# A change to a kernel

A Trainium2 kernel in raw Bass. Each change is traced through the code before it is run; then its result is given, and at the end why.

## The inputs

From the reference program:

~~~python
kernel_name = 'mk_prb_d1_jaxref_r4_d58d8e'
_drawn_inputs = setup_inputs
def setup_inputs(seed: int=0):
    np.random.seed(seed)
    _w = jnp.asarray
    def _L0_attn_setup():
        import jax, jax.numpy as jnp
        import numpy as np
        D_MODEL = 256
        N_HEADS = 16
        D_HEAD = D_MODEL // N_HEADS
        SEQ = 1024
        BATCH = 1
        key = jax.random.key(seed)
        kx, kq, kk, kv, ko = jax.random.split(key, 5)
        scale = (1.0 / D_MODEL) ** 0.5
        return {'x': jax.random.normal(kx, (BATCH, SEQ, D_MODEL), dtype=jnp.float32), 'W_Q': jax.random.normal(kq, (D_MODEL, D_MODEL), dtype=jnp.float32) * scale, 'W_K': jax.random.normal(kk, (D_MODEL, D_MODEL), dtype=jnp.float32) * scale, 'W_V': jax.random.normal(kv, (D_MODEL, D_MODEL), dtype=jnp.float32) * scale, 'W_o': jax.random.normal(ko, (D_MODEL, D_MODEL), dtype=jnp.float32) * scale}
    _L0_attn_in = _L0_attn_setup()
    def _L0_ffn_setup():
        import jax, jax.numpy as jnp
        import numpy as np
        E = 16
        F_C = 2.0
        D = 256
        I = 4 * D
        IS = 2 * D
        B, S = (4, 256)
        key = jax.random.key(seed)
        ks = jax.random.split(key, 8)
        w = 0.02
        return {'hidden_states': jax.random.normal(ks[0], (B, S, D), dtype=jnp.float32), 'gate_w': jax.random.normal(ks[1], (E, D), dtype=jnp.float32) * w, 'Wg': jax.random.normal(ks[2], (E, I, D), dtype=jnp.float32) * w, 'Wu': jax.random.normal(ks[3], (E, I, D), dtype=jnp.float32) * w, 'Wd': jax.random.normal(ks[4], (E, D, I), dtype=jnp.float32) * w, 'Sg': jax.random.normal(ks[5], (IS, D), dtype=jnp.float32) * w, 'Su': jax.random.normal(ks[6], (IS, D), dtype=jnp.float32) * w, 'Sd': jax.random.normal(ks[7], (D, IS), dtype=jnp.float32) * w}
    _L0_ffn_in = _L0_ffn_setup()
    _d = {'L0_attn_x': _L0_attn_in['x'], 'L0_attn_W_Q': _L0_attn_in['W_Q'], 'L0_attn_W_K': _L0_attn_in['W_K'], 'L0_attn_W_V': _L0_attn_in['W_V'], 'L0_attn_W_o': _L0_attn_in['W_o'], 'L0_ffn_gate_w': _L0_ffn_in['gate_w'], 'L0_ffn_Wg': _L0_ffn_in['Wg'], 'L0_ffn_Wu': _L0_ffn_in['Wu'], 'L0_ffn_Wd': _L0_ffn_in['Wd'], 'L0_ffn_Sg': _L0_ffn_in['Sg'], 'L0_ffn_Su': _L0_ffn_in['Su'], 'L0_ffn_Sd': _L0_ffn_in['Sd']}
    _x0 = _d['L0_attn_x']
    _d['L0_attn_x'] = jax.random.normal(jax.random.fold_in(jax.random.key(seed), 1), (1, 4096, 256), dtype=_x0.dtype)
    del _x0
    return _d
def setup_inputs(seed=0):
    import zlib
    import numpy as np
    out = dict(_drawn_inputs(seed))
    spreads = {}
    factors = {'L0_ffn_gate_w': 8.0,
     'L0_ffn_Wg': 8.0,
     'L0_ffn_Wu': 8.0,
     'L0_ffn_Wd': 8.0,
     'L0_attn_W_Q': 8.0,
     'L0_attn_W_K': 8.0,
     'L0_attn_W_V': 8.0,
     'L0_attn_W_o': 8.0,
     'L0_ffn_Sg': 8.0,
     'L0_ffn_Su': 8.0,
     'L0_ffn_Sd': 8.0}
    for name, (base, spread) in spreads.items():
        noise = np.random.default_rng([zlib.crc32(name.encode()), seed]).standard_normal(out[name].shape)
        drawn = base * np.exp(spread * noise) if base else spread * noise
        out[name] = jnp.asarray(drawn.astype(out[name].dtype))
    for name, factor in factors.items():
        out[name] = (out[name] * factor).astype(out[name].dtype)
    return out
~~~

## The kernel

This version passes the check below. Parts that the changes do not touch are left out, as marked.

~~~python
import concourse.bass as bass
from concourse import mybir
from contextlib import ExitStack
F32 = mybir.dt.float32
F32R = mybir.dt.float32r
BF16 = mybir.dt.bfloat16
I32 = mybir.dt.int32
U32 = mybir.dt.uint32
ACT = mybir.ActivationFunctionType
ALU = mybir.AluOpType
AX = mybir.AxisListType
P = 128
T = 4096
D = 256
DC = D // P
H = 16
DH = D // H
# ... lines 18 to 21 left out
NT = T // P
GT = 512
NG = T // GT
TG = GT // P
VW = 32
VD = DH + 1
HG = 4
NHG = H // HG
TERMS = [(0, 0), (0, 1), (1, 0)]
KR = len(TERMS) * DH
KM = KR + 2
HALF = P // 2
TW = D + E
HIGH, LOW = 0, 1
NEG = -1e30
EPS = 1e-5
class Core:
    def __init__(self, nc, ctx):
        self.nc, self.ctx = nc, ctx
    def sb(self, name, shape, dt=F32):
        return self.ctx.enter_context(self.nc.sbuf_tensor(name, shape, dt))
    def bank(self, name, dt=F32, n=1):
        return self.ctx.enter_context(self.nc.psum_tensor(name, [P, 512 * n], dt))
    def sem(self, name):
        return self.ctx.enter_context(self.nc.semaphore(name))
class Chain:
    def __init__(self, eng, sem, per=0, i=0):
        self.eng, self.sem, self.n, self.first = eng, sem, 0, (i * per if per else 0)
        self.per = per
# ... lines 51 to 59 left out
def constants(nc, k):
    k.identf = k.sb("identf", [P, P])
    k.half = [k.sb(f"half{n}", [P, P], BF16) for n in range(2)]
    k.before = k.sb("before", [P, P], BF16)
# ... lines 64 to 68 left out
    with nc.Block() as block:
        @block.gpsimd
        def _(eng):
            fills = [(k.identf, 0.0), (k.onesf, 1.0), (k.onesb, 1.0), (k.before, 1.0)]
# ... lines 73 to 76 left out
            for buf, op, base, ch, st, fill in [
                (k.identf, ALU.not_equal, 0, 1, -1, 1.0),
# ... lines 79 to 82 left out
            for i in range(2):
                rows = slice(i * HALF, (i + 1) * HALF)
                eng.wait_ge(s, len(fills) + 2 + 6 * i)
                for n in range(2):
                    for buf, op, ch, st, fill in [
                        (k.half[n], ALU.not_equal, 1, -1, 1.0),
                        (k.maskqk[n], ALU.is_ge, 1, -1, NEG),
                        (k.maskkq[n], ALU.is_ge, -1, 1, NEG),
# ... lines 91 to 97 stand in the diff
        X = [c.sb(f"p_x{s}", [P, TG, D]) for s in range(2)]
        XN = [c.sb(f"p_xn{s}", [P, TG, D]) for s in range(2)]
        XS = [c.sb(f"p_xs{s}", [P, DC, GT]) for s in range(2)]
        WQK = c.sb("p_wqk", [P, 2, DC, D])
        WVG = c.sb("p_wvg", [P, DC, D + E])
        VP = [c.sb(f"p_v{s}", [P, TG, H, VD]) for s in range(2)]
        PTS = [c.sb(f"p_parts{s}", [P, 4, 2, GT], F32R) for s in range(2)]
# ... lines 105 to 111 left out
        pT = [c.bank(f"p_pt{n}") for n in range(2)]
        pV = [c.bank(f"p_pv{n}") for n in range(2)]
        pQ = [c.bank(f"p_pq{n}") for n in range(4)]
        s_w = c.sem("p_w")
# ... lines 116 to 128 stand in the diff
        with nc.Block() as block:
            @block.sync
            def _(eng):
                for s in range(2):
                    eng.dma_start(X[s][:, :, :], xg[s]).then_inc(s_x[s], 16)
                for n, w in enumerate((wq, wk)):
                    eng.dma_start(WQK[:, n, :, :], w.rearrange("(c p) n -> p c n", p=P)).then_inc(s_w, 16)
                eng.dma_start(WVG[:, :, 0:D], wv.rearrange("(c p) n -> p c n", p=P)).then_inc(s_w, 16)
                eng.dma_start(WVG[:, :, D:D + E], gate.rearrange("(c p) n -> p c n", p=P)).then_inc(s_w, 16)
# ... lines 138 to 140 left out
                def table(g, s):
                    wait_alone(k, eng, s_xn, g + 1)
                    eng.dma_start(tabg[g][:, :, 0:D], XN[s][:, :, :]).then_inc(s_tab[s], 16)
                def group(i, s, loads, tables):
                    g = 2 * i + s
                    wait_alone(k, eng, s_xs, 2 * (g + 1) + 2)
                    eng.dma_start(k.xt[g], XS[s][:, :, :].rearrange("p d n -> p (d n)")).then_inc(s_xst[s], 16)
                    wait_alone(k, eng, s_vev, 4 * (g + 1) + 2)
                    eng.dma_start(vdg[g], VP[s][:, :, :, :].rearrange("p k h w -> p k (h w)")).then_inc(s_vst[s], 16)
                    if loads:
                        load(g + 3, 1 - s)
                    if tables:
                        table(g + 2, s)
                    for m in range(4):
                        wait_alone(k, eng, s_lo, 4 * g + m + 1 + 4)
                        rows = slice((m % 2) * P, (m % 2 + 1) * P)
                        eng.dma_start((k.qd if m < 2 else k.kd)[rows, :, bass.ds(g * GT, GT)],
                                      PTS[s][:, m, :, :].bitcast(F32)).then_inc(s_pst[s], 16)
                table(0, 0)
                load(2, 0)
                table(1, 1)
                with eng.Fori(0, NG // 2 - 2) as i:
                    for s in range(2):
# ... lines 164 to 178 stand in the diff
                eng.wait_ge(s_shd, 16 * len(shared) + 16)
            @block.vector
            def _(eng):
                ch = Chain(eng, s_dve)
                for s in range(2):
                    ch(eng.memset(VP[s][:, :, :, :], 0.0))
                for s in range(2):
                    ch(eng.memset(VP[s][:, :, :, DH:DH + 1], 1.0))
# ... lines 187 to 217 left out
                def values(i, s):
                    g = 2 * i + s
                    eng.wait_ge(s_vst[s], 16 * i + 16)
                    for t in range(TG):
# ... lines 222 to 225 left out
                        eng.tensor_copy(VP[s][:, t, :, 0:DH],
                                        ps[:, 0:D].rearrange("p (h d) -> p h d", h=H)).then_inc(s_vev, 1)
# ... lines 228 to 235 left out
                for s in range(2):
                    eng.sem_inc(s_vst[s], 16)
                norm(0, 0)
                norm(0, 1)
                with eng.Fori(0, NG // 2 - 1) as i:
                    for s in range(2):
                        g = 2 * i + s
                        values(i, s)
                        eng.wait_ge(s_tr, g + 1)
                        eng.wait_ge(s_tab[s], 16 * i + 16)
                        norm(i + 1, s)
# ... lines 247 to 255 stand in the diff
                    eng.sem_inc(s_pst[s], 64)
                    eng.sem_inc(s_xst[s], 16)
                def root(g):
                    eng.wait_ge(s_ve, g + 1)
                    eng.activation(SD[:, :], VE[:, :], ACT.Sqrt).then_inc(s_sd, 1)
                def rows(i, s):
                    g = 2 * i + s
                    eng.wait_ge(s_tr, g + 1)
                    eng.wait_ge(s_xst[s], 16 * i + 16)
                    for d in range(DC):
                        eng.copy(XS[s][:, d, :], pT[d][:, :]).then_inc(s_xs, 1)
                def group(i, s, ahead, roots):
                    g = 2 * i + s
                    if ahead:
                        rows(i + s, 1 - s)
                    if roots:
                        root(g + 2)
                    eng.wait_ge(s_pst[s], 64 * i + 64)
# ... lines 274 to 276 left out
                root(0)
                root(1)
                rows(0, 0)
                with eng.Fori(0, NG // 2 - 1) as i:
# ... lines 281 to 288 stand in the diff
                eng.sem_inc(s_vev, 2)
                eng.sem_inc(s_lo, 4)
                def turn(g, s):
                    eng.wait_ge(s_xn, g + 1)
                    eng.wait_ge(s_xs, 2 * g + 2)
                    for d in range(DC):
                        for t in range(TG):
                            last = eng.transpose(pT[d][:, t * P:(t + 1) * P], XN[s][:, t, d * P:(d + 1) * P],
                                                 k.identf[:, :])
                    last.then_inc(s_tr, 1)
                def group(i, s, ahead):
                    g = 2 * i + s
                    eng.wait_ge(s_xs, 2 * (g + 1) + 2)
                    for t in range(TG):
                        eng.wait_ge(s_vev, 4 * g + t + 1)
# ... lines 304 to 307 left out
                    if ahead:
# ... lines 309 to 316 left out
                eng.wait_ge(s_w, 64)
                with eng.Fori(0, NG // 2 - 1) as i:
                    for s in range(2):
# ... lines 320 to 325 stand in the diff
        k.TH = k.sb("r_th", [P, E], I32)
        k.BIT = k.sb("r_bit", [P, E], I32)
        k.CAND = k.sb("r_cand", [P, E], I32)
        k.GE = k.sb("r_ge", [P, E, NT], BF16)
        k.CN = k.sb("r_cn", [P, E])
        k.MK = k.sb("r_mk", [P, E], I32)
        k.RUN = k.sb("r_run", [P, E, NT])
        k.IOTA = k.sb("r_iota", [P, 32])
        k.PCOL = k.sb("r_pcol", [P, 1])
        k.TROW = k.sb("r_trow", [P, NT])
        k.ZB = k.sb("r_zb", [P, 512], BF16)
        k.s_cn = k.sem("r_scn")
        k.s_bis = k.sem("r_bis")
        k.s_slot, k.s_msk = k.sem("r_slot"), k.sem("r_msk")
        self.MX = k.sb("r_mx", [P, NT])
        self.ST = k.sb("r_st", [P, NT, E])
        self.s_d, self.s_lg, self.s_exp, self.s_dq, self.s_st, self.s_io = (
            k.sem(f"r_{n}") for n in ("d", "lg", "exp", "dq", "sst", "io"))
    def gpsimd(self, eng):
# ... lines 345 to 347 left out
        eng.iota(k.TROW[:, :], [[P, NT]], base=0, channel_multiplier=0, allow_small_or_imprecise_dtypes=True)
# ... lines 349 to 352 left out
    def scalar(self, eng):
        eng.wait_ge(self.s_lg, 1)
        eng.activation(self.k.SC[:, :, :], self.k.SC[:, :, :], ACT.Exp).then_inc(self.s_exp, 1)
    def sync(self, eng):
        eng.wait_ge(self.s_st, 1)
        eng.dma_start(self.k.table.rearrange("(t p) w -> p t w", p=P)[:, :, D:TW],
                      self.ST[:, :, :]).then_inc(self.s_dq, 16)
    def vector(self, eng):
        k, MX, ST, SC = self.k, self.MX, self.ST, self.k.SC
        ch = Chain(eng, self.s_d)
        by_t = SC[:, :, :].rearrange("p e t -> p t e")
        wide = MX[:, None, :].to_broadcast([P, E, NT])
        ch(eng.tensor_reduce(MX[:, :], by_t, AX.X, ALU.max))
        eng.tensor_tensor(SC[:, :, :], SC[:, :, :], wide, ALU.subtract).then_inc(self.s_lg, 1)
        eng.wait_ge(self.s_exp, 1)
        ch(eng.tensor_reduce(MX[:, :], by_t, AX.X, ALU.add))
        ch(eng.reciprocal(MX[:, :], MX[:, :]))
        ch(eng.tensor_tensor(SC[:, :, :], SC[:, :, :], wide, ALU.mult))
        eng.tensor_copy(ST[:, :, :], by_t).then_inc(self.s_st, 1)
        ch(eng.memset(k.TH[:, :], 0))
        ch(eng.memset(k.BIT[:, :], 1 << 30))
        count(eng, k, ch)
# ... lines 375 to 380 left out
class Tokens:
    def __init__(self, k):
        self.k = k
        self.XG = [[k.sb(f"t_x{s}{t}", [P, TW]) for t in range(TG)] for s in range(2)]
        self.IG = [k.sb(f"t_ig{s}", [P, TG], U32) for s in range(2)]
        self.s_ig = [k.sem(f"t_sig{s}") for s in range(2)]
        self.s_g = [k.sem(f"t_sg{s}") for s in range(2)]
        self.s_w = [k.sem(f"e_sw{s}") for s in range(2)]
# ... lines 389 to 403 left out
class Lists:
    def __init__(self, c, k):
        self.k = k
        self.OHI = [c.sb(f"l_ohi{s}", [P, E, 2, 16], BF16) for s in range(4)]
        self.ONE = [c.sb(f"l_one{s}", [P, E, 16], BF16) for s in range(4)]
        self.OLO = [c.sb(f"l_olo{s}", [P, E, 32], BF16) for s in range(4)]
        self.IDF = c.sb("l_idf", [P, 512])
        self.IDU = c.sb("l_idu", [16, E * 32], U32)
        self.s_one, self.s_oh, self.s_ohf = (c.sem(f"l_{n}") for n in ("sone", "oh", "ohf"))
        self.s_acc, self.s_idf, self.s_fin, self.s_ids, self.s_dq = (
            c.sem(f"l_{n}") for n in ("acc", "sidf", "fin", "ids", "dq"))
# ... lines 415 to 417 left out
    def rows_dve(self, eng, t, s):
        k = self.k
        eng.wait_ge(self.s_ohf, t + 1)
        eng.tensor_tensor(self.ONE[s][:, :, :], k.IOTA[:, None, 0:16].to_broadcast([P, E, 16]),
                          k.RUN[:, :, bass.ds(t, 1)].to_broadcast([P, E, 16]), ALU.is_equal).then_inc(self.s_one, 1)
        eng.tensor_tensor(self.OLO[s][:, :, :], k.IOTA[:, None, :].to_broadcast([P, E, 32]),
                          k.SC[:, :, bass.ds(t, 1)].to_broadcast([P, E, 32]), ALU.is_equal)
        eng.wait_ge(self.s_one, t + 1)
# ... lines 426 to 440 left out
    def turn_pe(self, eng, acc):
        eng.wait_ge(self.s_idf, 1)
        v = self.IDF[:, :].rearrange("p (q m) -> p q m", m=P)
        for f in range(4):
            for a in range(2):
                col = 32 * f + 16 * a
                last = eng.matmul(acc[0:16, f * P:(f + 1) * P], self.k.identf[:, col:col + 16],
# ... lines 448 to 455 left out
                        acc[0:16, :].rearrange("h (f q l) -> h q f l", f=4, l=32)).then_inc(self.s_ids, 1)
    def finish_sync(self, eng):
        eng.wait_ge(self.s_ids, 1)
# ... lines 459 to 465 stand in the diff
    NB = TG
    NKB = T // P
    BANKS, HEADS, SLOTS, PBUF = 4, 3, 8, 3
    TILES = [(g, j) for g in range(NHG) for j in (range(NQ) if g % 2 == 0 else range(NQ - 1, -1, -1))]
    LAST = len(TILES) - 1
    BLOCKS = [NB * (j + 1) for _, j in TILES]
    START = [sum(BLOCKS[:t]) for t in range(len(TILES) + 1)]
# ... lines 473 to 481 stand in the diff
        NMX = [c.sb(f"a_nb{n}", [HG * NB, 2, P], F32R) for n in range(2)]
        OT = [c.sb(f"a_ot{n}", [P, GT]) for n in range(2)]
        RD = [c.sb(f"a_rd{n}", [P, NB, HG]) for n in range(2)]
        AN = [c.sb(f"a_an{n}", [P, NB, HG * DH]) for n in range(2)]
# ... lines 486 to 495 stand in the diff
        soft = k.soft
        def flat(b):
            return b.rearrange("p e t -> p (e t)")
        FREE = V[0][:, :, :].rearrange("p b w -> p (b w)")
        SA, SE = FREE[:, 0:E * NT], FREE[:, E * NT:2 * E * NT]
        SLI, HII, LOI = (FREE[:, n * E * NT:(n + 1) * E * NT].bitcast(I32) for n in (2, 3, 4))
        ABV = k.GE[:, :, :]
        EQU = soft.ST[:, :, :].rearrange("p t e -> p (t e)").bitcast(BF16)[:, 0:E * NT].rearrange("p (e t) -> p e t", t=NT)
        SLOT_STEPS = [0, 3, 4, 6]
# ... lines 505 to 510 stand in the diff
            out = []
            for kc in range(TILES[t][1] + 1):
                for r in range(NB):
                    both = 2 * columns(t, r, kc) <= GT
                    out += [("unit", t, heads, r, kc, i) for heads in ([(0, 1)] if both else [(0,), (1,)]) for i in range(2)]
            return out
        UNITS = [units(t) for t in range(LAST + 1)]
        def skipped(blk):
            t, b = BLOCK[blk]
            return max(0, b - NB * TILES[t][1]) * P
        def diagonal(blk):
            t, b = BLOCK[blk]
            return b >= NB * TILES[t][1]
# ... lines 524 to 529 left out
        def windows():
            todo = []
            for blk in range(ALL):
                both = 2 * (GT - skipped(blk)) <= GT
                todo.append([("score", blk, heads, i) for heads in ([(0, 1)] if both else [(0,), (1,)]) for i in range(2)])
            out, issued, blk, pv, col = [], {}, 0, 0, skipped(0)
            while pv < ALL:
# ... lines 537 to 544 left out
                while pv < ALL and pv in issued and (room > 0 or short):
                    if issued[pv] + 1 > len(out) and not short and blk < ALL:
                        break
                    end = min(GT, col + max(room, P) // P * P)
# ... lines 549 to 551 left out
                    if col == GT:
# ... lines 553 to 563 left out
        OVER = {BLOCK[blk][0]: n for n, (_, pieces) in enumerate(WINDOWS) for blk, _, end in pieces}
        def plan():
            n = len(WINDOWS)
            others = [[] for _ in range(n)]
# ... lines 568 to 573 left out
            length = [100 + sum(60 + GT - skipped(blk) for blk, _ in items) / 2 + sum(2 * (y - x) for _, x, y in pieces)
# ... lines 575 to 585 left out
            for w in range(n):
# ... lines 587 to 593 left out
                while rest and room >= cost(rest[0]) / 2:
                    t = rest[0][1]
                    if t >= SLOTS and w < BEGIN[t - SLOTS + 1] + 5:
# ... lines 597 to 600 left out
                room = min(room, 300)
                lists[w] += others[w]
                for u in lists[w]:
                    assert u[0] != "max" or w < due[u[1]], (u, w)
# ... lines 605 to 611 stand in the diff
                          for i in range(2)] for blk in range(ALL)}
            for (items, pieces), ls in zip(WINDOWS, LISTS):
                us, row = [u for u in ls if u[0] == "unit"], []
                for blk, _ in items:
# ... lines 616 to 618 left out
                    row.append(("score", blk, *h))
                    tile = h[1]
                    if us:
                        u = next((u for u in us if u[5] != tile), us[0])
                        us.remove(u)
                        row.append(u)
                        tile = u[5]
                row += us
                row += [("piece", *piece) for piece in pieces]
                row += [u for u in ls if u[0] != "unit"]
                out.append(row)
# ... lines 630 to 632 left out
        USES = FIRST + [u for row in STREAM for u in row if u[0] not in ("score", "piece")] + TAIL
        AT = {u: n for n, u in enumerate(USES)}
        IN = {u: w for w, row in enumerate(STREAM) for u in row}
        SCORES = [u for row in STREAM for u in row if u[0] == "score"]
# ... lines 637 to 670 stand in the diff
                    eng.dma_start(av[:, j * NB:(j + 1) * NB, g * HG * DH:(g + 1) * HG * DH],
                                  AN[t % 2][:, :, :]).then_inc(s_as[t % 2], 16)
                def store_max(t):
                    eng.wait_ge(s_mf, BANKS + AT["max", t] + 1)
                    for n in range(2):
                        for i in range(2):
                            row = i * HALF + KR + n
# ... lines 678 to 692 stand in the diff
                for n in range(NQ):
                    fetch_kv(eng, 1, n)
                for w in range(len(WINDOWS)):
                    for t in range(LAST + 1):
                        if SLOTS <= t and w == BEGIN[t - SLOTS + 1] + 1:
                            eng.wait_ge(s_st, SCORED[START[t - SLOTS + 1] - 1])
                            fetch_q(t)
                        if IN.get(("max", t)) == w - 1:
                            store_max(t)
                        if IN.get(("out", t)) == w - 1:
                            store_rows(t)
                    for g in range(2, NHG):
                        n = w - OVER[(g - 1) * NQ - 1] - 5
                        if 0 <= n < NQ:
                            eng.wait_ge(s_pv, START[(g - 1) * NQ])
# ... lines 708 to 711 left out
                for t in range(LAST + 1 - SLOTS, LAST + 1):
                    eng.wait_ge(s_q[t % SLOTS], QS * (t // SLOTS + 1))
                    eng.wait_ge(s_nq[t % SLOTS], MS * (t // SLOTS + 1))
                eng.wait_ge(s_one, 64)
                for p in range(2):
                    for n in range(NQ):
# ... lines 718 to 725 stand in the diff
                    eng.tensor_copy(k.WSH[n][:, :, 0, :], k.WSH[n][:, :, 1, :].bitcast(F32)).then_inc(s_wh, 1)
                    eng.wait_ge(s_wh, n + 1)
                    eng.tensor_tensor(k.WSH[n][:, :, 1, :], k.WSH[n][:, :, 1, :].bitcast(F32),
                                      k.WSH[n][:, :, 0, :].bitcast(F32), ALU.subtract).then_inc(s_wl, 1)
                    eng.wait_ge(s_wl, n + 1)
            @block.vector
            def _(eng):
                def unit(u, ps):
                    _, t, heads, r, kc, i = u
                    w, mp = columns(t, r, kc), MP[t % 2][:, :, :].rearrange("p (i a r) n -> p i a r n", i=2, r=NB)
                    eng.tensor_reduce(mp[:, i, heads[0]:heads[-1] + 1, r, kc],
                                      ps[:, 0:len(heads) * w].rearrange("p (a n) -> p a n", n=w),
                                      AX.X, ALU.max).then_inc(s_mf, 1)
                    if AT[u] == FINAL[t]:
                        eng.wait_ge(s_mf, BANKS + AT[u] + 1)
                        eng.tensor_reduce(NM[t % 2][:, :], MP[t % 2][:, :, 0:TILES[t][1] + 1], AX.X, ALU.max,
                                          negate=True).then_inc(s_nm, 1)
                def maxima(t, ps):
                    nb = NMX[t % 2]
                    if t > 1:
                        eng.wait_ge(s_nq[(t - 2) % SLOTS], MS * ((t - 2) // SLOTS + 1))
                    eng.tensor_copy(nb[:, 0, :], ps[0:HG * NB, 0:P]).then_inc(s_sp, 1)
                    eng.wait_ge(s_sp, t + 1)
                    eng.tensor_tensor(nb[:, 1, :], ps[0:HG * NB, 0:P], nb[:, 0, :].bitcast(F32),
                                      ALU.subtract).then_inc(s_mf, 1)
                def bit(n, ps):
                    eng.tensor_scalar(k.MK[:, :], ps[:, 0:E], CAP - 0.5, None, ALU.is_ge).then_inc(s_mf, 1)
                    eng.wait_ge(s_mf, BANKS + AT["bit", n] + 1)
# ... lines 754 to 758 left out
                    else:
                        th = k.TH[:, :, None].bitcast(F32).to_broadcast([P, E, NT])
                        eng.tensor_tensor(ABV, k.SC[:, :, :], th, ALU.is_gt).then_inc(k.s_msk, 1)
                        eng.tensor_tensor(EQU, k.SC[:, :, :], th, ALU.is_equal).then_inc(k.s_msk, 1)
                def slot(n, ps):
# ... lines 764 to 766 left out
                    if n == 0:
                        eng.wait_ge(soft.s_io, 2)
                    if n % 2 == 0:
                        step(eng.tensor_tensor_scan(S, flat(k.RUN[:, :, :]), ps[:, :], 0.0, ALU.mult, ALU.add))
                        if n == 0:
                            step(eng.tensor_copy(k.CN[:, :], S.rearrange("p (e t) -> p e t", t=NT)[:, :, NT - 1]))
# ... lines 773 to 775 left out
                    eng.sem_inc(s_mf, 1)
                    if n == 3:
                        step(eng.tensor_tensor(SE.rearrange("p (e t) -> p e t", t=NT),
                                               SE.rearrange("p (e t) -> p e t", t=NT),
                                               k.CN[:, :, None].to_broadcast([P, E, NT]), ALU.add))
                        for V_, M in ((SA, ABV), (SE, EQU)):
                            step(eng.scalar_tensor_tensor(V_, V_, -float(T), flat(M), ALU.add, ALU.mult))
                        step(eng.scalar_tensor_tensor(SLI, SA, float(T), SE, ALU.add, ALU.add))
# ... lines 784 to 787 left out
                def rows(t, ps):
                    v = ps[:, :].rearrange("p (b h w) -> p b h w", b=NB, w=VW)
                    if t > 1:
                        eng.wait_ge(s_as[t % 2], 16 * (t // 2))
                    eng.reciprocal(RD[t % 2][:, :, :], v[:, :, :, DH]).then_inc(s_rd, 1)
                    eng.wait_ge(s_rd, t + 1)
                    eng.tensor_tensor(AN[t % 2][:, :, :].rearrange("p b (h d) -> p b h d", h=HG), v[:, :, :, 0:DH],
                                      RD[t % 2][:, :, :, None].to_broadcast([P, NB, HG, DH]),
                                      ALU.mult).then_inc(s_mf, 1)
                for n, u in enumerate(USES):
                    ps = pM[n % BANKS]
                    eng.wait_ge(s_mb, n + 1)
# ... lines 800 to 804 left out
                        bit(u[1], ps)
                    elif u[0] == "slot":
                        slot(u[1], ps)
                    else:
# ... lines 809 to 815 stand in the diff
                    n, off = NTH[u], skipped(blk)
                    w = GT - off
                    if blk >= PBUF:
                        eng.wait_ge(s_pv, blk - PBUF + 1)
                    eng.wait_ge(s_st, n + 1)
                    pr = PR[blk % PBUF][:, :, :].rearrange("p (a i) n -> p i a n", i=2)
                    eng.activation(pr[:, i, heads[0]:heads[-1] + 1, off:GT],
                                   pS[n % HEADS][:, 0:len(heads) * w].rearrange("p (a n) -> p a n", n=w),
                                   ACT.Exp).then_inc(s_ex, 1)
                def rows(t):
                    eng.wait_ge(s_pv, START[t + 1])
                    eng.copy(OT[t % 2][:, :], pO[:, :]).then_inc(s_ev, 1)
                for w, row in enumerate(STREAM):
                    for u in row:
                        if u[0] == "score":
                            exps(u)
                    for t in range(LAST + 1):
                        if OVER[t] == w:
                            rows(t)
            @block.tensor
            def _(eng):
                def unit(u, ps):
                    _, t, heads, r, kc, i = u
                    g, j = TILES[t]
                    if g < 2 and kc not in seen[t]:
                        eng.wait_ge(s_kv[g % 2][kc], KV * (g // 2 + 1))
                    if g > 1 and t % NQ == 0 and not seen[t]:
                        for n in range(NQ):
                            eng.wait_ge(s_kv[g % 2][n], KV * (g // 2 + 1))
                    if not seen[t]:
                        eng.wait_ge(s_q[t % SLOTS], QS * (t // SLOTS + 1))
# ... lines 847 to 852 stand in the diff
                                          skip_group_check=True)
                    if kc < j:
                        last.then_inc(s_mb, 1)
                def unit_mask(u):
                    _, t, heads, r, kc, i = u
                    if kc == TILES[t][1]:
                        w, lo = (r + 1) * P, slice(i * HALF, (i + 1) * HALF)
                        for n in range(1, len(heads) + 1):
# ... lines 861 to 863 left out
                        last.then_inc(s_mb, 1)
                def maxima(t, ps):
                    eng.wait_ge(s_nm, t + 1)
                    return eng.transpose(ps[0:HG * NB, 0:P], NM[t % 2][:, :], k.identf[:, :])
# ... lines 868 to 874 left out
                def rows(t, ps):
                    eng.wait_ge(s_ev, t + 1)
                    for r in range(NB):
                        last = eng.transpose(ps[:, r * P:(r + 1) * P], OT[t % 2][:, r * P:(r + 1) * P], k.identf[:, :])
                    return last
                def use(u):
                    n = AT[u]
                    ps = pM[n % BANKS]
                    if n >= BANKS:
                        eng.wait_ge(s_mf, n + 1)
# ... lines 885 to 895 left out
                    last.then_inc(s_mb, 1)
                def score(u):
                    _, blk, heads, i = u
# ... lines 899 to 901 left out
                    if b == 0 and u == next(s for s in SCORES if s[1] == blk):
                        eng.wait_ge(s_nq[t % SLOTS], MS * (t // SLOTS + 1))
# ... lines 904 to 911 left out
                def score_mask(u):
                    _, blk, heads, i = u
# ... lines 914 to 932 left out
                eng.sem_inc(s_mf, BANKS)
# ... lines 934 to 937 left out
                eng.wait_ge(s_one, 64)
                eng.wait_ge(s_pad, 2)
# ... lines 940 to 957 left out
def mix(nc, k, x, wo, sg, su, sd, out):
    ctx = ExitStack()
# ... lines 960 to 964 left out
    with ctx:
# ... lines 966 to 975 left out
        pT = c.bank("m_pt")
# ... lines 977 to 990 left out
        with nc.Block() as block:
            @block.sync
            def _(eng):
# ... lines 994 to 1012 left out
                for s in range(2):
                    eng.wait_ge(s_out[s], 16 * (NG // 2 + 1))
            @block.gpsimd
            def _(eng):
                for g in range(NG):
# ... lines 1018 to 1020 left out
                    eng.tensor_copy(XP[s][:, :, HIGH, :], XT[s][:, :, :]).then_inc(s_xh, 1)
# ... lines 1022 to 1029 left out
            def _(eng):
                with eng.Fori(0, NG // 2) as i:
                    for s in range(2):
                        g = 2 * i + s
                        for ic in range(IC):
                            m = IC * g + ic
                            if ic < DC:
                                eng.wait_ge(s_t, DC * g + ic + 1)
                                eng.copy(AT[:, ic, HIGH, :], pT[:, :]).then_inc(s_ah, 1)
# ... lines 1039 to 1042 left out
                            eng.copy(HP[ic % 4][:, HIGH, :], HF[ic % 2][:, :]).then_inc(s_hh, 1)
            @block.vector
            def _(eng):
                def group(i, s, listed):
                    g = 2 * i + s
                    for ic in range(IC):
# ... lines 1049 to 1053 left out
                        if ic < DC:
                            eng.wait_ge(s_ah, DC * g + ic + 1)
                            low(eng, (AT[:, ic, HIGH, :], AT[:, ic, LOW, :]), pT[:, :]).then_inc(s_al, 1)
# ... lines 1057 to 1079 left out
            def _(eng):
# ... lines 1081 to 1092 left out
                def rows(lhs, rhs, terms, first, last):
# ... lines 1094 to 1136 left out
def experts(nc, k, out):
    ctx = ExitStack()
# ... lines 1139 to 1141 left out
    with ctx:
# ... lines 1143 to 1154 left out
        pT = [c.bank(f"e_pt{n}") for n in range(DC)]
# ... lines 1156 to 1165 left out
        rows = out.rearrange("a t d -> (a t) d")
        def gate_up(s, ic):
            return WGU[s][:, :, :, ic * P:(ic + 1) * P].rearrange("p w c n -> p (w c) n")
        def ahead(i, s, ic):
            if ic + AHEAD < IC:
                return i, s, ic + AHEAD
            return i + s, 1 - s, ic + AHEAD - IC
        with nc.Block() as block:
            @block.sync
            def _(eng):
# ... lines 1176 to 1196 left out
            def _(eng):
# ... lines 1198 to 1214 left out
            def _(eng):
                def high_gate_up(i, s, ic):
# ... lines 1217 to 1220 left out
                    eng.copy(WGUP[:, ic, HIGH, :, :], gate_up(s, ic)).then_inc(s_guh, 1)
                def high_down(i, s, ic):
                    eng.copy(WDP[:, ic, HIGH, :], WD[s][:, ic, :]).then_inc(s_dh, 1)
                def tokens(e, s, d):
                    if d == 0:
                        eng.wait_ge(s_t, e + 1)
                    eng.copy(XT[s][:, d, HIGH, :], pT[d][:, :]).then_inc(s_xh, 1)
# ... lines 1228 to 1234 left out
                with eng.Fori(0, E // 2) as i:
                    for s in range(2):
                        e = 2 * i + s
                        for ic in range(IC):
# ... lines 1239 to 1244 left out
                            eng.copy(HP[ic % 4][:, HIGH, :], HF[ic % 2][:, :]).then_inc(s_hh, 1)
# ... lines 1246 to 1250 left out
            def _(eng):
# ... lines 1252 to 1272 left out
                with eng.Fori(0, E // 2) as i:
                    for s in range(2):
# ... lines 1275 to 1279 left out
                        for ic in range(IC):
# ... lines 1281 to 1286 left out
                            eng.tensor_tensor(HP[ic % 4][:, LOW, :], HF[ic % 2][:, :],
                                              HP[ic % 4][:, HIGH, :].bitcast(F32), ALU.subtract).then_inc(s_hl, 1)
# ... lines 1289 to 1298 left out
            def _(eng):
# ... lines 1300 to 1346 left out
def program(nc, x, wq, wk, wv, wo, gate, wg, wu, wd, sg, su, sd, out):
    with ExitStack() as ctx:
        k = Core(nc, ctx)
        k.table = nc.dram_tensor("gather_table", (T, TW), F32, kind="Internal").ap()
        k.qd = nc.dram_tensor("q_parts", (D, 2, T), F32, kind="Internal").ap()
        k.kd = nc.dram_tensor("k_parts", (D, 2, T), F32, kind="Internal").ap()
        k.vd = nc.dram_tensor("v_padded", (T, H * VD), F32, kind="Internal").ap()
        k.attn = nc.dram_tensor("attention", (T, D), F32, kind="Internal").ap()
        k.xt = nc.dram_tensor("xn_t", (NG, P, DC * GT), F32, kind="Internal").ap()
        k.shared = [nc.dram_tensor(f"shared{n}", tuple(w.shape), F32, kind="Internal").ap()
                    for n, w in enumerate((sg, su, sd, wo))]
        k.ones = nc.dram_tensor("ones", (2, T), F32, kind="Internal").ap()
        k.idx = nc.dram_tensor("tokens_of_experts", (E, CAP), U32, kind="Internal").ap()
        k.s_alone = {e: k.sem(f"alone_{n}")
                     for n, e in (("dve", nc.vector.engine), ("pool", nc.gpsimd.engine), ("sp", nc.sync.engine))}
        constants(nc, k)
        k.tokens = Tokens(k)
        with ExitStack() as inner:
            k.ctx = inner
# ... lines 1366 to 1373 stand in the diff
def kernel(**inputs):
    import numpy as np
    import concourse.bacc as bacc
# ... lines 1377 to 1379 left out
    laid = {
        "x": np.ascontiguousarray(inputs["L0_attn_x"]),
        "wq": np.ascontiguousarray(inputs["L0_attn_W_Q"]),
        "wk": np.ascontiguousarray(inputs["L0_attn_W_K"]),
        "wv": np.ascontiguousarray(inputs["L0_attn_W_V"]),
        "wo": np.ascontiguousarray(inputs["L0_attn_W_o"]),
        "gate": turned("L0_ffn_gate_w"),
# ... lines 1387 to 1389 left out
        "sg": turned("L0_ffn_Sg"),
        "su": turned("L0_ffn_Su"),
        "sd": turned("L0_ffn_Sd"),
# ... lines 1393 to 1396 left out
    out = nc.dram_tensor("out", (1, T, D), F32, kind="ExternalOutput").ap()
# ... lines 1398 to 1400 left out
~~~

## The check

Each version is built for the chip and then run in the instruction-level simulator with its race detector on. The run must end, and the outputs must be finite and agree with the reference within bounds. A version can fail by a data race, a semaphore race, a deadlock, NaN or inf, wrong values, a read of memory that it has not written, or a refusal by the build. The simulator fills memory that was never written with NaN and refuses most reads of bytes that still belong to an earlier tile.

## Change 1, to the kernel above

~~~diff
--- before.py
+++ after.py
@@ -91,7 +91,57 @@
                     ]:
                         eng.affine_select(out=buf[rows, :], in_=buf[rows, :], pattern=[[st, P]], compare_op=op,
                                           fill=fill, base=ch * n * HALF, channel_multiplier=ch).then_inc(s, 1)
-def project(nc, k, x, wq, wk, wv, gate, shared):
+class Front:
+    KV = 16 * 5
+    def __init__(self, k):
+        self.k = k
+        self.KT = k.sb("a_k0", [HALF + KM, 2, T], F32R)
+        self.QT = [k.sb(f"a_q{n}", [HALF + KM, 2, GT], F32R) for n in range(2)]
+        self.V = k.sb("a_v0", [P, NT, HG * VD + VW - VD])
+        self.s_kv = [k.sem(f"a_kv0{n}") for n in range(NG)]
+        self.s_q = [k.sem(f"a_sq{n}") for n in range(2)]
+        self.s_one, self.s_pad = k.sem("a_one"), k.sem("a_pad")
+        self.s_tab, self.s_xst, self.s_vst, self.s_pst = (
+            [k.sem(f"p_{n}{s}") for s in range(2)] for n in ("tab", "xst", "vst", "pst"))
+    def keys(self, eng, KT, V, sem, g, n):
+        k = self.k
+        kv = k.kd.rearrange("(a i d) t n -> i d t a n", i=2, d=DH)
+        vv = k.vd.rearrange("(b p) w -> p b w", p=P)
+        for i in range(2):
+            row, heads, cols = i * HALF, slice(2 * g, 2 * g + 2), slice(n * GT, (n + 1) * GT)
+            eng.dma_start(KT[row:row + 2 * DH, :, cols].bitcast(F32),
+                          kv[i, :, :, heads, cols].rearrange("d t a n -> (d t) a n")).then_inc(sem, 16)
+            eng.dma_start(KT[row + 2 * DH:row + KR, :, cols].bitcast(F32),
+                          kv[i, :, HIGH, heads, cols]).then_inc(sem, 16)
+        eng.dma_start(V[:, n * TG:(n + 1) * TG, 0:HG * VD],
+                      vv[:, n * TG:(n + 1) * TG, g * HG * VD:(g + 1) * HG * VD]).then_inc(sem, 16)
+    def queries(self, eng, QT, sem, g, j):
+        qv = self.k.qd.rearrange("(a i d) t n -> i d t a n", i=2, d=DH)
+        for i in range(2):
+            row = i * HALF
+            for rows, part in ((slice(row, row + 2 * DH, 2), HIGH), (slice(row + 1, row + 2 * DH, 2), HIGH),
+                               (slice(row + 2 * DH, row + KR), LOW)):
+                eng.dma_start(QT[rows, :, :].bitcast(F32),
+                              qv[i, :, part, 2 * g:2 * g + 2, j * GT:(j + 1) * GT]).then_inc(sem, 16)
+    def ones(self, eng, KT):
+        for i in range(2):
+            eng.dma_start(KT[i * HALF + KR:i * HALF + KM, :, :].bitcast(F32),
+                          self.k.ones[:, None, :].to_broadcast([2, 2, T])).then_inc(self.s_one, 16)
+    def ahead(self, eng, n):
+        eng.wait_ge(self.s_pst[n], 64 + 64)
+        eng.wait_ge(self.s_vst[n], 16 + 16)
+        self.queries(eng, self.QT[n], self.s_q[n], 0, n)
+        self.keys(eng, self.KT, self.V, self.s_kv[n], 0, n)
+    def stored(self, eng):
+        for s in range(2):
+            eng.wait_ge(self.s_pst[s], 64 * (NG // 2) + 64)
+            eng.wait_ge(self.s_vst[s], 16 * (NG // 2) + 16)
+    def tables(self, eng):
+        eng.wait_ge(self.k.soft.s_dq, 16)
+        for s in range(2):
+            eng.wait_ge(self.s_tab[s], 16 * (NG // 2))
+            eng.wait_ge(self.s_xst[s], 16 * (NG // 2) + 16)
+def project(nc, k, x, wq, wk, wv, gate, shared, front):
     ctx = ExitStack()
     c = Core(nc, ctx)
     with ctx:
@@ -116,13 +166,9 @@
         s_shd = c.sem("p_shd")
         s_x = [c.sem(f"p_sx{s}") for s in range(2)]
         s_ve, s_sd, s_xn, s_dve = (c.sem(f"p_{n}") for n in ("ve", "sd", "xn_", "dve"))
-        s_tab = [c.sem(f"p_tab{s}") for s in range(2)]
+        s_tab, s_xst, s_vst, s_pst = front.s_tab, front.s_xst, front.s_vst, front.s_pst
         s_tr, s_xs, s_qk, s_v, s_vev = (c.sem(f"p_{n}") for n in ("tr", "xs", "qk", "v", "vev"))
-        s_xst = [c.sem(f"p_xst{s}") for s in range(2)]
         s_hi, s_lo = (c.sem(f"p_{n}") for n in ("hi", "lo"))
-        s_vst = [c.sem(f"p_vst{s}") for s in range(2)]
-        s_pst = [c.sem(f"p_pst{s}") for s in range(2)]
-        s_vp = c.sem("p_vp")
         xg = x.rearrange("a (g k p) d -> (a g) p k d", k=TG, p=P)
         tabg = k.table.rearrange("(g k p) w -> g p k w", k=TG, p=P)
         vdg = k.vd.rearrange("(g k p) w -> g p k w", k=TG, p=P)
@@ -164,15 +210,15 @@
                         group(i, s, True, True)
                 for n in range(NG - 4, NG):
                     group(n // 2, n % 2, n + 3 < NG, n + 2 < NG)
+                    if n == NG - 4:
+                        eng.wait_ge(s_shd, 16 * len(shared) + 16)
+                        front.ones(eng, front.KT)
+                    if n < NG - 2:
+                        front.ahead(eng, n - (NG - 4))
                 k.soft.sync(eng)
-                eng.wait_ge(k.soft.s_dq, 16)
-                for s in range(2):
-                    eng.wait_ge(s_tab[s], 16 * (NG // 2))
-                    eng.wait_ge(s_xst[s], 16 * (NG // 2) + 16)
-                    eng.wait_ge(s_pst[s], 64 * (NG // 2) + 64)
-                    eng.wait_ge(s_vst[s], 16 * (NG // 2) + 16)
             @block.gpsimd
             def _(eng):
+                eng.memset(front.V[:, :, HG * VD:], 0.0).then_inc(front.s_pad, 1)
                 eng.dma_start(k.ones.rearrange("r (p n) -> (r p) n", n=P), k.onesf[0:2 * T // P, :]).then_inc(s_shd, 16)
                 for n, w in enumerate(shared):
                     eng.dma_start(k.shared[n], w).then_inc(s_shd, 16)
@@ -247,9 +293,10 @@
                         rest(i, s)
                 for s in range(2):
                     values(NG // 2 - 1, s)
+                    if s == 1:
+                        eng.wait_ge(s_vev, 4 * NG + 2)
+                        k.soft.vector(eng)
                     rest(NG // 2 - 1, s)
-                eng.wait_ge(s_vev, 4 * NG + 2)
-                k.soft.vector(eng)
             @block.scalar
             def _(eng):
                 for s in range(2):
@@ -281,8 +328,9 @@
                     for s in range(2):
                         group(i, s, True, True)
                 for s in range(2):
+                    if s == 1:
+                        k.soft.scalar(eng)
                     group(NG // 2 - 1, s, s == 0, False)
-                k.soft.scalar(eng)
             @block.tensor
             def _(eng):
                 eng.sem_inc(s_xs, 2)
@@ -320,6 +368,8 @@
                         group(i, s, True)
                 for s in range(2):
                     group(NG // 2 - 1, s, s == 0)
+                for n in range(10):
+                    eng.matmul(pT[0][:, 0:P], k.identf[:, :], k.identf[:, :], start=True, stop=True)
 class Scores:
     def __init__(self, k):
         self.k = k
@@ -459,7 +509,7 @@
         eng.dma_start(self.k.idx.rearrange("e (h l) -> h e l", l=32),
                       self.IDU[:, :].rearrange("h (e l) -> h e l", l=32)).then_inc(self.s_dq, 16)
         eng.wait_ge(self.s_dq, 16)
-def attend(nc, k, shared):
+def attend(nc, k, shared, front):
     ctx = ExitStack()
     c = Core(nc, ctx)
     NQ = T // GT
@@ -473,9 +523,9 @@
     ALL = START[-1]
     BLOCK = [(t, b) for t in range(len(TILES)) for b in range(BLOCKS[t])]
     with ctx:
-        KT = [c.sb(f"a_k{n}", [HALF + KM, 2, T], F32R) for n in range(2)]
-        QT = [c.sb(f"a_q{n}", [HALF + KM, 2, GT], F32R) for n in range(SLOTS)]
-        V = [c.sb(f"a_v{n}", [P, NKB, HG * VD + VW - VD]) for n in range(2)]
+        KT = [front.KT, c.sb("a_k1", [HALF + KM, 2, T], F32R)]
+        QT = [*front.QT, *[c.sb(f"a_q{n}", [HALF + KM, 2, GT], F32R) for n in range(2, SLOTS)]]
+        V = [front.V, c.sb("a_v1", [P, NKB, HG * VD + VW - VD])]
         PR = [c.sb(f"a_p{n}", [P, HG, GT]) for n in range(PBUF)]
         MP = [c.sb(f"a_mp{n}", [P, HG * NB, NQ]) for n in range(2)]
         NM = [c.sb(f"a_nm{n}", [P, HG * NB]) for n in range(2)]
@@ -486,10 +536,11 @@
         pM = [c.bank(f"a_pm{n}") for n in range(BANKS)]
         pS = [c.bank(f"a_ps{n}") for n in range(HEADS)]
         pO = c.bank("a_po")
-        s_kv = [[c.sem(f"a_kv{p}{n}") for n in range(NQ)] for p in range(2)]
-        s_q = [c.sem(f"a_sq{n}") for n in range(SLOTS)]
+        s_kv = [front.s_kv, [c.sem(f"a_kv1{n}") for n in range(NQ)]]
+        s_q = [*front.s_q, *[c.sem(f"a_sq{n}") for n in range(2, SLOTS)]]
         s_nq = [c.sem(f"a_nq{n}") for n in range(SLOTS)]
-        s_one, s_pad, s_mb, s_mf, s_nm, s_sp = (c.sem(f"a_{n}") for n in ("one", "pad", "mb", "mf", "snm", "sp"))
+        s_one, s_pad = front.s_one, front.s_pad
+        s_mb, s_mf, s_nm, s_sp = (c.sem(f"a_{n}") for n in ("mb", "mf", "snm", "sp"))
         s_st, s_ex, s_pv, s_ev, s_rd = (c.sem(f"a_{n}") for n in ("st", "ex", "pv", "ev", "srd"))
         s_as = [c.sem(f"a_as{n}") for n in range(2)]
         s_ws, s_wh, s_wl = (c.sem(f"a_{n}") for n in ("sws", "wh", "wl"))
@@ -505,6 +556,7 @@
         SPAN = 5
         BITS = 32
         CHUNK = 3 * P
+        DENSE = {0: 2, 1: 2, 2: 1}
         def columns(t, r, kc):
             return GT if kc < TILES[t][1] else (r + 1) * P
         def units(t):
@@ -605,7 +657,7 @@
             assert not rest
             return first, lists
         FIRST, LISTS = plan()
-        HEAD = [u[1] for u in FIRST if u[0] == "max"]
+        HEAD = len([u for u in FIRST if u[0] == "max"])
         def stream():
             out, tile = [], 0
             left = {blk: [(heads, i) for heads in ([(0, 1)] if 2 * (GT - skipped(blk)) <= GT else [(0,), (1,)])
@@ -637,34 +689,17 @@
         NTH = {u: n for n, u in enumerate(SCORES)}
         SCORED = [max(n for u, n in NTH.items() if u[1] == blk) + 1 for blk in range(ALL)]
         FINAL = {t: max(n for n, u in enumerate(USES) if u[0] == "unit" and u[1] == t) for t in range(LAST + 1)}
-        qv = k.qd.rearrange("(a i d) t n -> i d t a n", i=2, d=DH)
-        kv = k.kd.rearrange("(a i d) t n -> i d t a n", i=2, d=DH)
-        vv = k.vd.rearrange("(b p) w -> p b w", p=P)
         av = k.attn.rearrange("(b p) w -> p b w", p=P)
         KV = 16 * 5
         QS = 16 * 6
         MS = 16 * 2 * 2
         def fetch_kv(eng, g, n):
-            for i in range(2):
-                row, heads, keys = i * HALF, slice(2 * g, 2 * g + 2), slice(n * GT, (n + 1) * GT)
-                eng.dma_start(KT[g % 2][row:row + 2 * DH, :, keys].bitcast(F32),
-                              kv[i, :, :, heads, keys].rearrange("d t a n -> (d t) a n")).then_inc(s_kv[g % 2][n], 16)
-                eng.dma_start(KT[g % 2][row + 2 * DH:row + KR, :, keys].bitcast(F32),
-                              kv[i, :, HIGH, heads, keys]).then_inc(s_kv[g % 2][n], 16)
-            eng.dma_start(V[g % 2][:, n * NB:(n + 1) * NB, 0:HG * VD],
-                          vv[:, n * NB:(n + 1) * NB, g * HG * VD:(g + 1) * HG * VD]).then_inc(s_kv[g % 2][n], 16)
+            front.keys(eng, KT[g % 2], V[g % 2], s_kv[g % 2][n], g, n)
         with nc.Block() as block:
             @block.sync
             def _(eng):
                 def fetch_q(t):
-                    g, j = TILES[t]
-                    for i in range(2):
-                        row = i * HALF
-                        for rows, part in ((slice(row, row + 2 * DH, 2), HIGH), (slice(row + 1, row + 2 * DH, 2), HIGH),
-                                           (slice(row + 2 * DH, row + KR), LOW)):
-                            eng.dma_start(QT[t % SLOTS][rows, :, :].bitcast(F32),
-                                          qv[i, :, part, 2 * g:2 * g + 2, j * GT:(j + 1) * GT]
-                                          ).then_inc(s_q[t % SLOTS], 16)
+                    front.queries(eng, QT[t % SLOTS], s_q[t % SLOTS], *TILES[t])
                 def store_rows(t):
                     g, j = TILES[t]
                     eng.wait_ge(s_mf, BANKS + AT["out", t] + 1)
@@ -678,15 +713,14 @@
                             eng.dma_start(QT[t % SLOTS][row:row + 1, :, :].bitcast(F32).rearrange("o a n -> o (a n)"),
                                           NMX[t % 2][i * 2 * NB:(i + 1) * 2 * NB, n, :].bitcast(F32)
                                           ).then_inc(s_nq[t % SLOTS], 16)
-                for n in range(SLOTS):
+                front.stored(eng)
+                front.tables(eng)
+                for n in range(HEAD, SLOTS):
                     fetch_q(n)
-                    if n == 1:
-                        for p in range(2):
-                            for i in range(2):
-                                eng.dma_start(KT[p][i * HALF + KR:i * HALF + KM, :, :].bitcast(F32),
-                                              k.ones[:, None, :].to_broadcast([2, 2, T])).then_inc(s_one, 16)
-                    if n >= SLOTS - len(HEAD):
-                        store_max(n - SLOTS + len(HEAD))
+                    if n < 2 * HEAD:
+                        store_max(n - HEAD)
+                    if n == 2 * HEAD:
+                        front.ones(eng, KT[1])
                 for n, w in enumerate(shared):
                     eng.dma_start(k.WSH[n][:, :, 1, :].bitcast(F32),
                                   w.rearrange("(c p) n -> p c n", p=P)).then_inc(s_ws, 16)
@@ -718,8 +752,7 @@
                         eng.wait_ge(s_kv[p][n], KV * NHG // 2)
             @block.gpsimd
             def _(eng):
-                for p in range(2):
-                    eng.memset(V[p][:, :, HG * VD:], 0.0).then_inc(s_pad, 1)
+                eng.memset(V[1][:, :, HG * VD:], 0.0).then_inc(s_pad, 1)
                 soft.gpsimd(eng)
                 eng.wait_ge(s_ws, 16 * len(shared))
                 for n in range(len(shared)):
@@ -809,7 +842,8 @@
                         rows(u[1], ps)
             @block.scalar
             def _(eng):
-                for n in range(NQ):
+                front.stored(eng)
+                for n in range(HEAD, NQ):
                     fetch_kv(eng, 0, n)
                 def exps(u):
                     _, blk, heads, i = u
@@ -847,6 +881,8 @@
                     seen[t].add(kc)
                     w = columns(t, r, kc)
                     tile = slice(i * HALF, i * HALF + KR)
+                    for _ in range(DENSE.get(t, 0)):
+                        eng.matmul(ps[:, 0:P], k.identf[:, :], k.identf[:, :], start=True, stop=True)
                     for n, a in enumerate(heads):
                         last = eng.matmul(ps[:, n * w:(n + 1) * w], QT[t % SLOTS][tile, a, r * P:(r + 1) * P],
                                           KT[g % 2][tile, a, kc * GT:kc * GT + w], start=n == 0, stop=kc < j,
@@ -1366,8 +1402,12 @@
             k.SC = k.sb("scores", [P, E, NT])
             k.soft = Scores(k)
             k.WSH = [k.sb(f"wsh{n}", [P, w.shape[0] // P, 2, w.shape[1]], F32R) for n, w in enumerate((sg, su, sd, wo))]
-            project(nc, k, x, wq, wk, wv, gate, (sg, su, sd, wo))
-            attend(nc, k, k.shared)
+            with ExitStack() as early:
+                k.ctx = early
+                front = Front(k)
+                project(nc, k, x, wq, wk, wv, gate, (sg, su, sd, wo), front)
+                attend(nc, k, k.shared, front)
+            k.ctx = inner
             k.tokens.room(k, [w.rearrange("e (c p) n -> e p c n", p=P) for w in (wg, wu, wd)])
             mix(nc, k, x, wo, sg, su, sd, out)
             experts(nc, k, out)
~~~

### Trace

1. The hunks in order:
- The new `Front` class owns `a_k0`, `a_q0`, `a_q1`, `a_v0`, `s_kv[0]`, `s_q[0:2]`, `s_one`, `s_pad` and project's `s_tab`, `s_xst`, `s_vst`, `s_pst`. It also holds the loaders `keys`, `queries`, `ones`, and the waits `stored` and `tables`.
- `project` takes its store semaphores from `front` and drops `s_vp`.
- project sync issues `front.ones` after group 4 and `front.ahead` after groups 4 and 5. Its five final waits are removed.
- project gpsimd zeroes the tail of `front.V`.
- project vector runs `k.soft.vector` before the last `rest`. project scalar runs `k.soft.scalar` before the last `group`.
- project tensor adds ten matmuls into `pT[0]`.
- `attend` takes slot 0 of `KT` and `V` and slots 0 and 1 of `QT` from front. The others are allocated in `c`.
- `DENSE` and an integer `HEAD` are added, and the fetch helpers are delegated.
- attend sync begins with `stored` and `tables`, then fetches slots `HEAD..7`. `ones(KT[1])` comes at `n == 2 * HEAD`.
- attend gpsimd zeroes only `V[1]`. attend scalar waits on `stored`, then fetches keys from `HEAD`.
- `unit` adds DENSE matmuls. `program` adds the `early` stack.

2. Does `ahead` read DRAM too soon? For n=0 it waits `s_pst[0]` >= 128 and `s_vst[0]` >= 32. Scalar seeds 64, and group 0 adds 4 x 16 = 64, giving 128. Vector seeds 16, and group 0 adds 16, giving 32. Could group 2 supply part of the 128? Its writes to `PTS[0]` sit behind scalar's `eng.wait_ge(s_pst[s], 64 * i + 64)`, which is 128 at i=1, so its stores cannot exist earlier. `values` orders `VP` in the same way with 16*1+16 = 32. The columns read, `j=n` of `qd` and `kd` and blocks 4n..4n+3 of `vd`, belong to group n. This closes.

3. `front.ones` reads `k.ones`. The wait on `s_shd` is 16*4+16 = 80, which is all five Pool DMAs, so no subset can meet it. It writes rows KR..KM of each half, while `keys` writes rows 0..KR. These are disjoint.

4. Does the moved softmax deadlock? `soft.scalar` waits `s_lg`, which vector raises after `values(3,1)` and `s_vev` >= 34 (2 + 32). Those values need tensor's group 7, which first waits `s_xs` >= 18. Scalar reaches 18 in `group(3,0)` through `rows(3,1)`, before `soft.scalar`. `VP[1]` needs `s_vst[1]` >= 64, met by group 5's store, which sync issues with no need of group 7. The last `rest` and the last scalar group follow on both engines. The printed waits form no cycle. The body of `count` is left out.

5. Do the ten extra matmuls hit a read of `pT[0]`? Its last reader is `rows(3,1)`, whose two copies bring `s_xs` to 18, and tensor waited for 18 at the head of `group(3,1)`. Both operands are `identf` in fp32, and the result is never read. This is clean.

6. DENSE matmuls write `ps[:, 0:P]` with start=True. The unit's own first matmul starts again, and the Trainium skill's PSUM page says `first_mm` clears the bits of the whole bank, so the junk is overwritten. The next head writes columns whose bits are clear. The operands are written constants. This is clean as far as the printed lines of `use` order the bank through `s_mf`.

7. SBUF during project: front adds 32768 + 2*4096 + 32*83*4 = 51584 bytes. The listed project tensors come to 72320 bytes and `WSH` to 28672, which stays well below about 208 KiB with the small buffers. attend holds the same tensors as before.

8. The removed waits are next. Project's sync now ends with group 7's stores and the score store in flight. The remaining waits are `stored` and `tables` at the head of attend's sync and `stored` on attend's scalar. Project's final scalar group only waits `s_pst[1]` >= 64*3+64 = 256, which covers group 5. Nobody in project waits for 320. Project's Pool ends at `eng.wait_ge(s_shd, 16 * len(shared) + 16)`, which says nothing of `PTS`. A block boundary lines up instruction streams, but these stores of sync are finished only when their semaphores say so; the Trainium skill's DMA page names the completion semaphore as the ordering an author has.

9. Does some attend engine write freed project bytes before those waits? Sync waits for both first. Scalar's early DMAs write `KT[0]` and `V[0]`, which are front's and not reused. Pool begins with `eng.memset(V[1][:, :, HG * VD:], 0.0).then_inc(s_pad, 1)`, and no wait stands before it.

10. Where does `V[1]` lie? With scoped allocation, both `project` and `attend` begin just above front. Offsets per partition in project:
- `X` 0-8192, `XN` to 16384, `XS` to 24576
- `WQK` to 28672, `WVG` to 30848, `VP` to 39552
- `PTS[0]` 39552-55936, `PTS[1]` 55936-72320

In attend:
- `a_k1` 0-32768
- `a_q2`..`a_q7` 6 x 4096, to 57344
- `a_v1` 57344-67968

So `a_v1` lies wholly inside the former `PTS[1]`. The memset writes 15 floats in each of 32 blocks on all 128 partitions.

11. `PTS[1]` is the source of group 7's four stores. Sync issues the last after `wait_alone(k, eng, s_lo, 4 * g + m + 1 + 4)`, at g=7, m=3, which is 36. Behind it stand only the score DMA and the block end. A 512 KiB transfer needs over a microsecond plus the roughly 2 µs fixed cost. The memset is the first Pool instruction of the next block. No semaphore links the read of `PTS[1]` to the Pool write. The earlier version waited `s_pst[s]` >= 320 in project, which ordered exactly this pair.

12. Could a different placement save it? Any placement that reuses the freed bytes in order gives the overlap above. Only an allocator that puts `a_v1` elsewhere, or a block end that also awaits DMA queues, would remove it. Neither is shown, and the explicit waits formerly at the block's end speak against the second.

13. Remaining places: `s_one` reaches 32 in project plus 32 in attend, matching tensor's 64, and `s_pad` reaches 2. `ones(KT[1])` now follows `store_max(0)` and `store_max(1)` on sync, so tensor must run its FIRST uses before `wait_ge(s_one, 64)`. Lines 934 to 937 are left out and cannot settle that. `HEAD` must be 2 to match front's two slots; `plan` is partly left out as well.

14. Weighing: the early loads, moved softmax and dummy matmuls close. The Pool memset of `V[1]` over bytes that an in-flight store still reads is unordered on every schedule, given in-order reuse of space. A data race is the forecast; a hang in attend's head is a weaker possibility that rests on unprinted lines.

Verdict before the run: it fails with a data race (chance of passing: 27 in 100).

### Result

The version read memory that it had not written, or went out of bounds.

~~~text
RuntimeError: Attempt to read data for sbuf tensor p_parts1 (id: 59) accessed memory that's potentially conflicting with
  - a_v1 (line 42, 
~~~

## Trying a fix

Steps 9 to 11 found this fault. The message's `p_parts1` is project's `PTS[1]`, and `a_v1` is `V[1]`; the message is cut after "line 42,". The Pool memset needs group 7's store completions first. `front.stored(eng)` before it supplies them and keeps the early loads.

~~~diff
--- before.py
+++ after.py
@@ -753,4 +753,5 @@
             @block.gpsimd
             def _(eng):
+                front.stored(eng)
                 eng.memset(V[1][:, :, HG * VD:], 0.0).then_inc(s_pad, 1)
                 soft.gpsimd(eng)
~~~

`s_pst[s]` >= 320 and `s_vst[s]` >= 80 count every store of `PTS` and `VP`, so no read of `p_parts1` remains when Pool writes `a_v1`. These stores are already issued in project, so the wait closes no cycle, and no space or count changes. The scalar engine's `PR` writes already stand behind `stored`. The remaining risk is a fault hidden by this one, likely the `s_one` order or the left-out head of attend's tensor stream. Chance of passing: 85 in 100.

The patched version passed the check.

The patched version passed, which confirms that the missing wait before the Pool memset was the fault and that no second fault hid behind it; it was not run on a chip. The patch cures it. It asks somewhat more than the conflict needs, since `stored` also waits for `s_pst[0]` and both `s_vst`, and `soft.gpsimd` now starts behind it too. The early loads stay. The printed lines show no other place to mend.

## Why change 1 failed

The deciding rule is on the Trainium skill's DMA page: the ordering an author has is the completion semaphore, and its full count says that the data has landed, so that the reads of the source are over too. Before the change, project's own final waits on `s_pst` and `s_vst` kept the block from ending until group 7's stores were complete, so every engine of attend began behind them. A chip could store zeros into the parts (not run).

The trace in hindsight. Steps 8 to 11 reached the real cause; step 14 went wrong with "A data race is the forecast". It assumed that an unordered pair over reused space is reported as a race. Step 10 had already placed the pair in two tensors, and the check names, apart from races, a refusal of reads of bytes that still belong to an earlier tile. Here the reader is the earlier tensor and the conflicting one is the newer; the message shows that such a late read is refused as well.

Step 11 is loose too. It follows the last store, m=3 (`s_lo` 36), but `PTS[s][:, m, :, :]` for m=3 starts 12288 bytes into the tensor, while `a_v1` ends 12032 in, by the offsets of step 10. Only m 0 to 2 overlap.

The weaker suspicion in step 13, a hang over `HEAD` and `s_one`, stands on lines that the patched version keeps, and that version ends.

To carry over. When a change drops the store waits at the end of a block whose SBUF the next block reuses, check every engine's first write there against the stores still in flight. Where the bytes belong to two different tensors, the simulator may refuse the read as a conflict, as it did here, and not report a race.
